# A change to a kernel

A Trainium2 kernel in Tile for eight cores. Each change is traced through the code before it is run; then its result is given, and at the end why.

## The inputs

From the reference program:

~~~python
kernel_name = 'mk_seq_preln_d2_jaxref_r4_d866c9'
~~~

The reference program's inputs, by name, type and shape, before any split over the cores:

~~~text
L0_attn_x: bfloat16 [16, 512, 256]
L0_attn_w_qkv: bfloat16 [256, 768]
L0_attn_b_qkv: bfloat16 [768]
L0_attn_w_out: bfloat16 [256, 256]
L0_attn_b_out: bfloat16 [256]
L0_ffn_U1: bfloat16 [256, 64]
L0_ffn_V1: bfloat16 [64, 1024]
L0_ffn_b1: bfloat16 [1024]
L0_ffn_U2: bfloat16 [1024, 64]
L0_ffn_V2: bfloat16 [64, 256]
L0_ffn_b2: bfloat16 [256]
L1_attn_Wqkv: bfloat16 [16, 48]
L1_attn_bqkv: bfloat16 [48]
L1_attn_Wr: bfloat16 [256, 256]
L1_attn_br: bfloat16 [256]
L1_ffn_w_up: bfloat16 [1024, 256]
L1_ffn_w_down: bfloat16 [256, 1024]
~~~

## The kernel

This version passes the check below. Parts that the changes do not touch are left out, as marked.

~~~python
import numpy as np
from concourse import mybir
from concourse.kernels.custom_comms.operand import get_peer_info
from concourse.libnrt import ArmIdentity
F32 = mybir.dt.float32
BF = mybir.dt.bfloat16
ACT = mybir.ActivationFunctionType
ALU = mybir.AluOpType
AX = mybir.AxisListType
# ... lines 10 to 30 stand in the diff
    def run(self, *streams):
        live = []
        def start(gen, serial, t, prio):
            st = [gen, serial, t, None, t, False, prio]
            if advance(st):
                live.append(st)
        def advance(st):
            while True:
                try:
                    r = next(st[0])
                except StopIteration:
                    return False
# ... lines 43 to 49 stand in the diff
                    grant(st, r)
                elif r[0] == "pipe":
                    st[5] = r[1]
                    if not r[1]:
                        st[2] = max(st[2], st[4])
                elif r[0] == "unlock":
                    self.held[r[1]] -= 1
                    self.done["free", r[1]] = st[2]
                elif r[0] == "done":
                    self.done[r[1]] = self.last if not st[1] else st[4]
                else:
                    start(r[1], r[2], self.last if not st[1] else st[4], st[6] + 0.1)
        def grant(st, r):
            if r[0] == "lock":
# ... lines 64 to 70 stand in the diff
            clk = {}
            pen = 0
            for e, c in st[3]:
                eng = e[0]
                if eng == "A" and len(e) > 1 and self.table not in (None, e):
                    c += 1.28
                    pen = SWITCH
# ... lines 78 to 83 left out
        while live:
            moved = False
            cand = []
            for st in live:
# ... lines 88 to 96 left out
                cand.append((*plan(st), st))
# ... lines 98 to 100 left out
            first = min(c[0] for c in cand) + WINDOW
            b, t, clk, st = max((c for c in cand if c[0] <= first), key=lambda c: (c[3][6], -c[0]))
            self.clk.update(clk)
            for e, c in st[3]:
                if e[0] == "A" and len(e) > 1:
# ... lines 106 to 116 left out
def ac(n, k=1, psum=True):
    return k * (0.055 if psum else 0.095) + n * 0.000833
def dv(n, k=1, rate=1):
    return k * 0.067 + n / 960 / rate
class K:
    def __init__(self, tc, ins, outs):
        self.tc, self.nc, self.ins, self.out = tc, tc.nc, ins, outs[0]
    def load(self):
        nc, ins, cp = self.nc, self.ins, self.cp
        sp, ac = nc.sync, nc.scalar
# ... lines 127 to 141 left out
        ident = nc.inline_tensor(np.eye(128, dtype=np.float32), name="ident_c")
        self.idf = cp.tile([128, 128], F32, name="idf")
        self.ident = cp.tile([128, 128], BF, name="ident")
        ldx(0, 0, sp)
        ac.dma_start(out=self.idf[:], in_=ident[:, :])
# ... lines 147 to 150 left out
        ac.dma_start(out=self.bq0[:], in_=ins["L0_attn_b_qkv"][:].partition_broadcast(128))
# ... lines 152 to 154 left out
        self.wdT = cp.tile([128, 8, 256], BF, name="wdT")
        sp.dma_start_transpose(out=self.wuT[:], in_=ins["L1_ffn_w_up"][:, :])
        sp.dma_start_transpose(out=self.wdT[:], in_=ins["L1_ffn_w_down"][:, :])
        self.mhalf = cp.tile([128, 4], F32, name="mhalf")
        nc.gpsimd.memset(self.mhalf[:], -0.5)
        self.phalf = cp.tile([128, 4], F32, name="phalf")
        nc.gpsimd.memset(self.phalf[:], 0.5)
        self.ones1 = cp.tile([1, 512], BF, name="ones1")
        nc.gpsimd.memset(self.ones1[:], 1.0)
        self.QK = {s: cp.tile([128, 4, 2, 16, 32], BF, name=f"QK{s}") for s in range(2)}
# ... lines 165 to 176 left out
        self.V = {}
# ... lines 178 to 180 left out
        self.QT = {s: cp.tile([128, 4, 2, 512], BF, name=f"QT{s}") for s in range(2)}
        self.AT = {s: cp.tile([128, 4, 256], BF, name=f"AT{s}") for s in range(2)}
        xt = {s: cp.tile([128, 4, 256], F32, name=f"X{s}") for s in range(2)}
        self.X = {(k, s): xt[s] for k in range(3) for s in range(2)}
        self.xnT = {s: cp.tile([128, 2, 512], BF, name=f"xnT{s}") for s in range(2)}
        self.atT = {s: cp.tile([128, 2, 512], BF, name=f"atT{s}") for s in range(2)}
        self.PT = {s: cp.tile([65, 512], BF, name=f"PT{s}") for s in range(2)}
        self.QTT = {s: cp.tile([65, 512], BF, name=f"QTT{s}") for s in range(2)}
        self.H = {s: self.QK[s][:].rearrange("p a b c d -> p (a b c d)").rearrange("p (f n) -> p f n", f=8) for s in range(2)}
# ... lines 190 to 196 left out
    def load2(self):
        nc, ins, cp = self.nc, self.ins, self.cp
        sp = nc.sync
# ... lines 200 to 215 left out
        self.U1 = mat("L0_ffn_U1", 256, 64)
        self.V1 = cp.tile([65, 1024], BF, name="V1")
        sp.dma_start(out=self.V1[0:64, :], in_=ins["L0_ffn_V1"][:, :])
        sp.dma_start(out=self.V1[64:65, :], in_=ins["L0_ffn_b1"][:].rearrange("(o n) -> o n", o=1))
        self.U2 = mat("L0_ffn_U2", 1024, 64)
        self.V2 = cp.tile([65, 256], BF, name="V2")
        sp.dma_start(out=self.V2[0:64, :], in_=ins["L0_ffn_V2"][:, :])
        sp.dma_start(out=self.V2[64:65, :], in_=ins["L0_ffn_b2"][:].rearrange("(o n) -> o n", o=1))
# ... lines 224 to 227 left out
        for qk in range(2):
# ... lines 229 to 238 left out
            for r2 in range(2):
                t = cp.tile([128, 128], BF, name=f"bd{qk}{r2}")
                nc.gpsimd.memset(t[:], 0.0)
                for hh in range(4):
                    sp.dma_start(
                        out=t[64 * r2 + 16 * hh:64 * r2 + 16 * hh + 16, 32 * hh:32 * hh + 16],
                        in_=W[:, 16 * qk:16 * qk + 16],
                    )
                self.bd[qk, r2] = t
        self.bdv = cp.tile([128, 128], BF, name="bdv")
        nc.gpsimd.memset(self.bdv[:], 0.0)
        for h in range(8):
            sp.dma_start(out=self.bdv[16 * h:16 * h + 16, 16 * h:16 * h + 16], in_=W[:, 32:48])
        self.bv = cp.tile([128, 16], BF, name="bv")
        sp.dma_start(out=self.bv[:], in_=bq[32:48].partition_broadcast(128))
        self.Wr = mat("L1_attn_Wr", 256, 256)
        self.br = row("L1_attn_br", 256)
    def qk_ones(self, s):
        self.nc.gpsimd.memset(self.QK[s][:, :, 0, :, 16:32], 0.25)
        self.nc.gpsimd.memset(self.QK[s][:, :, 1, :, 16:32], 1.0)
    def tern_sum(self):
        nc = self.nc
        self.tsum = self.cp.tile([128, 2], F32, name="tsum")
        for i, w in enumerate((self.wuT, self.wdT)):
# ... lines 263 to 266 left out
    def tern(self):
        nc, cp = self.nc, self.cp
        ps = self.ps.tile([128, 512], F32, name="mm", tag="mm")
        nc.tensor.matmul(ps[:, 0:2], lhsT=self.onesf[:], rhs=self.tsum[:], start=True, stop=True)
        thr = cp.tile([128, 2], F32, name="thr")
        nthr = cp.tile([128, 2], F32, name="nthr")
        nc.vector.tensor_scalar(thr[:], ps[:, 0:2], 0.5 / (1024 * 256), None, op0=ALU.mult)
        nc.vector.tensor_scalar(nthr[:], ps[:, 0:2], -0.5 / (1024 * 256), None, op0=ALU.mult)
        neg = self.y[:].rearrange("p a b -> p (a b)")
        for i, w in enumerate((self.wuT, self.wdT)):
            wf = w[:].rearrange("p a b -> p (a b)")
            nc.vector.tensor_scalar(neg, wf, nthr[:, i:i + 1], None, op0=ALU.is_lt)
# ... lines 279 to 284 stand in the diff
        n = b - a
        mv = wk.tile([128, 4, 2], F32, name="mv", tag="mv", bufs=4)
        st = wk.tile([128, 4, 6], F32, name="st", tag="st", bufs=4)
        yield ("pipe", True)
        for it in range(a, b):
            yield [("V", 0.34)]
            nc.vector.bn_stats(st[:, it - a, :], src(it))
        yield ("pipe", False)
        yield [("V", 0.08 * n)]
        for it in range(a, b):
            nc.vector.bn_aggr(mv[:, it - a, :], st[:, it - a, :])
        rs = wk.tile([128, 4], F32, name="rs", tag="rs", bufs=4)
        if act:
            yield [("Ars", 0.1)]
            nc.scalar.activation(rs[:, 0:n], mv[:, 0:n, 1], ACT.Abs_reciprocal_sqrt, bias=self.eps[:, 0:1])
        else:
            yield [("P", 0.4 + n * 0.24 * (1 if extra is None else 2))]
            nc.gpsimd.tensor_scalar(rs[:, 0:n], mv[:, 0:n, 1], 1e-5, None, op0=ALU.add)
            nc.gpsimd.tensor_tensor(rs[:, 0:n], rs[:, 0:n], self.mhalf[:, 0:n], op=ALU.pow)
            if extra is not None:
                a_ = self.rms(mv, rs, n)
                yield [("V", 0.6)]
                rs = extra(a_, rs, n)
        nb = wk.tile([128, 4], F32, name="nb", tag="nb", bufs=4)
        yield [("V", 0.08)]
        nc.vector.scalar_tensor_tensor(
# ... lines 311 to 339 stand in the diff
        nc.gpsimd.tensor_tensor(a[:, 0:n], mv[:, 0:n, 1], self.phalf[:, 0:n], op=ALU.pow)
        nc.gpsimd.tensor_tensor(a[:, 0:n], a[:, 0:n], rs[:, 0:n], op=ALU.mult)
        return a
    def qkv0(self, s, fast=False):
        nc, wk = self.nc, self.wk
        if fast:
            nc.gpsimd.tensor_scalar(
                self.bq0[:, 256:512], self.bq0[:, 256:512], -2.0, 0.0, op0=ALU.mult, op1=ALU.add
            )
# ... lines 349 to 365 stand in the diff
                        start=kt == 0, stop=fast and kt == 1,
                    )
                if not fast:
# ... lines 369 to 390 stand in the diff
                if fast and qk == 0:
# ... lines 392 to 403 stand in the diff
            for qk, o in ((0, 16), (1, 19)):
                n_, l_ = nrm[:, :, 16 * qk:16 * qk + 16], lo[:, :, 16 * qk:16 * qk + 16]
                sl = [QK[:, :, qk, :, o + j] for j in range(3)]
                if step == 0:
                    nc.vector.tensor_copy(sl[0], n_)
                elif step == 1:
                    nc.vector.tensor_tensor(l_, n_, sl[0], op=ALU.subtract)
                elif step == 2:
# ... lines 412 to 434 stand in the diff
        (384, ((3, 3, 1), (2, 2, 2))),
    )
    BASE = (0, 384, 896, 1280)
    OFF = {
        (1, 1): 0, (0, 0): 128, (0, 1): 256, (0, 2): 384, (0, 3): 512, (1, 2): 640, (1, 3): 768,
        (3, 3): 896, (2, 2): 1024, (2, 3): 1152,
    }
    CS = ((0,), (1, 2))
    def sc_mm(self, t, s, g, hh, c, rows):
        QT, r0 = self.QT[s], 32 * hh
        off = 0
        for jb, q0, nq in self.CH[c][1]:
            w = 128 * nq
            self.nc.tensor.matmul(
                t[:, off:off + w],
                lhsT=QT[r0:r0 + rows, g, 1, 128 * jb:128 * jb + 128],
                rhs=QT[r0:r0 + rows, g, 0, 128 * q0:128 * q0 + w],
                start=off == 0, stop=True, skip_group_check=True,
            )
            off += w
    def newP(self, l, s, g):
        self.P[l, s, g] = self.pp.tile([128, 4, 1280], BF, name="P", tag="P")
    def dens(self):
        nc = self.nc
        todo = [(s, g, c, hh) for s in range(2) for g in range(4) for c in range(3) for hh in range(4)]
        ahead = []
        def issue():
            s, g, c, hh = todo[len(ahead)]
            t = self.sp.tile([128, 512], F32, name="sc", tag="den", bufs=2)
            self.sc_mm(t, s, g, hh, c, 22)
            ahead.append(t)
        for i, (s, g, c, hh) in enumerate(todo):
            while len(ahead) < min(i + 2, len(todo)):
                s2, g2 = todo[len(ahead)][0:2]
                if len(ahead) > i and ("QT", s2, g2) not in self.w.done:
                    break
                yield ("need", ("QT", s2, g2), 0.2)
                issue()
            n = self.CH[c][0]
            yield [("Ars", ac(n))]
            if (0, s, g) not in self.P:
                self.newP(0, s, g)
            nc.scalar.activation(
                self.P[0, s, g][:, hh, self.BASE[c]:self.BASE[c + 1]], ahead[i][:, 0:n], ACT.Abs_reciprocal_sqrt,
                bias=self.eps[:, 1:2],
# ... lines 480 to 491 stand in the diff
            self.sc_mm(t, s, g, hh, c, 16)
            ahead.append(t)
        for i, (s, g, half, c, hh) in enumerate(todo):
            yield ("need", ("D", s, g, c), 0.2)
            while len(ahead) < min(i + 3, len(todo)) and ("QT", todo[len(ahead)][0], todo[len(ahead)][1]) in self.w.done:
                issue()
            n = self.CH[c][0]
            P = self.P[0, s, g]
            yield [("V", dv(n))]
            v = P[:, hh, self.BASE[c]:self.BASE[c + 1]]
            nc.vector.tensor_tensor(v, ahead[i][:, 0:n], v, op=ALU.mult)
            if (c, hh) not in ((0, 2), (2, 2)):
                continue
            a, b = (0, 384) if half == 0 else (384, 1280)
            yield [("V", dv(1536, 1, 2) if half == 0 else dv(2688, 1, 2))]
            if half:
                v = P[:, 3, a:b]
                nc.gpsimd.tensor_tensor(v, v, v, op=ALU.mult)
                v = P[:, 0:3, a:b]
            else:
                v = P[:, :, a:b]
            nc.vector.tensor_tensor(v, v, v, op=ALU.mult)
            yield [("V", dv(1536 if half == 0 else 2688, 1, 4))]
            nc.vector.tensor_scalar(v, v, SMAX * 4, None, op0=ALU.min)
            yield ("done", ("T", s, g, half, 0))
            if half:
                v = P[:, 3, a:b]
# ... lines 519 to 526 stand in the diff
        v = P[:, :, o:o + 256]
        nc.gpsimd.affine_select(
            out=v, in_=v, pattern=[[0, 8], [1, 128]], compare_op=ALU.is_gt if strict else ALU.is_ge,
            fill=1.0 if strict else 0.0, base=0, channel_multiplier=-1,
        )
    def pv(self, l, s, g, half):
        nc, wk = self.nc, self.wk
        yield [("P", 1.25)]
        self.diag(self.P[l, s, g], half, l == 1)
        if l == 1:
            for e in (2, 4)[1 - s:]:
                yield ("need", ("V1", s, e), 0.2)
        yield ("lock", "O")
        yield [("T", 0.4 + 0.6 * half)]
        V = self.V[l, s]
        O = self.op.tile([128, 2, 4, 17], F32, name="O", tag="O")
        first = True
        if l == 1:
            for i in range(2):
                it = 2 * half + i
                for jb in range(it + 1, 4):
                    nc.tensor.matmul(
                        O[:, i, :, :].rearrange("p h d -> p (h d)"), lhsT=self.onesP[:],
                        rhs=V[:, jb, 4 * g:4 * g + 4, :].rearrange("p h d -> p (h d)"),
                        start=first, stop=True, skip_group_check=True,
                    )
                    first = False
        for hh in range(4):
            h = 4 * g + hh
            P = self.P[l, s, g][:, hh, :]
            for i in range(2):
                it = 2 * half + i
                for jb in range(it + 1):
                    o = self.OFF[jb, it]
                    nc.tensor.matmul(
                        O[:, i, hh, :], lhsT=P[:, o:o + 128], rhs=V[:, jb, h, :],
                        start=first, stop=True, skip_group_check=True,
# ... lines 564 to 566 left out
        rl = self.norm(O, s, g, 2 * half, 2)
        nc.gpsimd.tensor_scalar(
            self.ok[:, 8 * l + 4 * s + g, 8 * half:8 * half + 8], rl[:, 0:2, :].rearrange("p a b -> p (a b)"),
            1.0 / LIMIT, None, op0=ALU.is_ge,
        )
        yield ("unlock", "O")
        yield ("done", ("pv", l, s, g, half))
    def norm(self, O, s, g, a, n):
        nc, wk = self.nc, self.wk
        rl = wk.tile([128, 4, 4], F32, name="rl", tag="rl", bufs=3)
        nc.vector.reciprocal(rl[:, 0:n, :], O[:, :, :, 16])
        nc.vector.tensor_tensor(
            self.AT[s][:, a:a + n, 64 * g:64 * g + 64].rearrange("p t (h d) -> p t h d", d=16), O[:, :, :, 0:16],
            rl[:, 0:n, :].unsqueeze(3).to_broadcast([128, n, 4, 16]), op=ALU.mult,
        )
        return rl
    def ex(self, s, g, half):
        nc = self.nc
        for k in range(1 + half):
            yield ("need", ("T", s, g, half, k if half else 1), 0.15)
            P = self.P[0, s, g]
            v = P[:, 2 * k:2 * k + 2, 384:1280] if half else P[:, :, 0:384]
            yield [("Aexp", ac(1536 if half == 0 else 1792, 1, False))]
            nc.scalar.activation(v, v, ACT.Exp, scale=0.25, bias=self.shift[:])
# ... lines 591 to 622 stand in the diff
        return self.oproj(s, self.Wr, self.br, self.X[1, s], self.X[2, s], halves)
    def up(self, s, its, mm, act, tab):
        nc = self.nc
        H = self.H[s]
# ... lines 627 to 719 stand in the diff
        def extra(a, rs, n):
            nc.vector.tensor_scalar(a[:, 0:n], a[:, 0:n], 1e-8, None, op0=ALU.add)
            nc.vector.reciprocal(a[:, 0:n], a[:, 0:n])
            nc.vector.tensor_tensor(a[:, 0:n], a[:, 0:n], rs[:, 0:n], op=ALU.mult)
            return a
        yield from self.ln(lambda it: X[:, it, :], s, extra, its=its)
        H = self.H[s]
        def mm(dst, f, c, n, st):
            for kt in range(2):
                nc.tensor.matmul(
                    dst, lhsT=self.wuT[:, kt, 128 * f:128 * f + 128], rhs=self.xnT[s][:, kt, c:c + n],
                    start=st and kt == 0, stop=kt == 1, skip_group_check=True,
                )
        yield from self.up(s, its, mm, ACT.Gelu, "Ag1")
        for it in range(*its):
            yield ("spawn", self.down(s, it), True)
# ... lines 736 to 765 stand in the diff
        QT, V = self.QT[s], self.V[l, s]
        for g in range(4):
            O = self.op.tile([128, 4, 4, 17], F32, name="O", tag="O")
            first = True
            for it in range(4):
                w = 128 * (it + 1)
                nk = w if l == 0 else 512
                for hh in range(4):
                    r0 = 32 * hh
                    t = self.sp.tile([128, 512], F32, name="sc", tag="dd", bufs=3)
                    nc.tensor.matmul(
                        t[:, 0:w], lhsT=QT[r0:r0 + 16, g, 0, 128 * it:w], rhs=QT[r0:r0 + 16, g, 1, 0:w],
# ... lines 778 to 780 left out
                    if l == 0:
                        t2 = self.sp.tile([128, 512], F32, name="sc", tag="den", bufs=2)
                        nc.tensor.matmul(
                            t2[:, 0:w], lhsT=QT[r0:r0 + 22, g, 0, 128 * it:w], rhs=QT[r0:r0 + 22, g, 1, 0:w],
# ... lines 785 to 787 left out
                        nc.scalar.activation(R[:, 0:w], t2[:, 0:w], ACT.Abs_reciprocal_sqrt, bias=self.eps[:, 1:2])
                        nc.vector.tensor_tensor(S[:, 0:w], t[:, 0:w], R[:, 0:w], op=ALU.mult)
                        nc.vector.tensor_tensor(S[:, 0:w], S[:, 0:w], S[:, 0:w], op=ALU.mult)
# ... lines 791 to 800 left out
                    nc.vector.tensor_reduce(out=m[:], in_=S[:, 0:nk], axis=AX.X, op=ALU.max)
                    nm = sl.tile([128, 1], F32, name="nm", tag="nm")
                    nc.vector.tensor_scalar(nm[:], m[:], -0.25, None, op0=ALU.mult)
                    P = sl.tile([128, 512], BF, name="Pb", tag="Pb")
                    nc.scalar.activation(P[:, 0:nk], S[:, 0:nk], ACT.Exp, scale=0.25, bias=nm[:])
                    pt = self.ps.tile([128, 4, 128], BF, name="tp", tag="mm")
                    for jb in range(nk // 128):
                        nc.tensor.transpose(pt[:, jb, :], P[:, 128 * jb:128 * jb + 128], self.ident[:])
                    PT = sl.tile([128, 4, 128], BF, name="PTs", tag="PTs")
# ... lines 810 to 829 left out
    def flag(self):
        nc, wk = self.nc, self.wk
        okm = wk.tile([128, 1], F32, name="okm", bufs=1)
        nc.vector.tensor_reduce(out=okm[:], in_=self.ok[:].rearrange("p a b -> p (a b)"), axis=AX.X, op=ALU.min)
        ps = self.ps.tile([128, 512], F32, name="mm", tag="mm")
# ... lines 835 to 843 left out
    def send(self, cc, sem, s, its):
# ... lines 845 to 874 left out
    def flags(self, cc, sem):
        nc, wk = self.nc, self.wk
# ... lines 877 to 879 left out
        fm = wk.tile([1, 1], F32, name="fm", bufs=1)
        nc.vector.tensor_reduce(out=fm[:], in_=self.fls[:].rearrange("p a b -> p (a b)"), axis=AX.X, op=ALU.min)
        self.fi = self.cp.tile([1, 1], mybir.dt.int32, name="fi")
        nc.vector.tensor_copy(self.fi[:], fm[:])
    def again(self, rv):
        nc, tc = self.nc, self.tc
        with tc.If(rv < TRIG), tc.sbuf_pool(name="ev", bufs=1) as ev:
            with tc.sbuf_pool(name="sl", bufs=2) as self.sl:
                self.redo()
            every = ev.tile([128, 8, 2048], BF, name="every")
            mine = self.y[:].rearrange("p t d -> p (t d)")
            with tc.collective(replica_groups=[list(range(8))], shared_outs=[every[:]], sems=1) as cc:
# ... lines 892 to 895 left out
    def exps(self, order):
        for s, g, half in order:
            yield from self.ex(s, g, half)
    def att1(self, s, its, cs):
        half = its[0] // 2
        for g in range(4):
            for e in (2, 4)[1 - s:its[1] // 2]:
# ... lines 903 to 910 stand in the diff
        halves = range(its[0] // 2, its[1] // 2)
        for h in halves:
            for g in range(4):
                yield ("need", ("pv", 0, s, g, h), 0.2)
        yield from self.oproj0(s, halves)
        yield from self.ffn0(s, its)
        cs = [c for h in halves for c in self.CS[h]]
        yield ("spawn", self.att1(s, its, cs), False)
        yield from self.qkv1(s, its)
    def chain1(self, s, its):
        halves = range(its[0] // 2, its[1] // 2)
        for h in halves:
            for g in range(4):
                yield ("need", ("pv", 1, s, g, h), 0.2)
        yield from self.oproj1(s, halves)
        yield ("need", "tern", 0)
        yield from self.ffn1(s, its)
        for it in range(*its):
            yield ("need", ("y", s, it), 0.1)
        yield [("P", 0.1)]
        self.send(self.cc, self.cc.sems[s + its[0] // 2], s, its)
    def terns(self):
        yield ("need", ("D", 1, 3, 2), 0.0)
        yield [("A", 3.6)]
        self.tern_sum()
        yield ("need", ("pv", 1, 0, 0, 0), 0.0)
        yield [("V", 3.0)]
        self.tern()
        yield ("done", "tern")
    def flagss(self):
        for s in range(2):
            for g in range(4):
                for h in range(2):
                    yield ("need", ("pv", 1, s, g, h), 3.0)
        yield [("V", 0.4)]
        self.flags(self.cc, self.cc.sems[3])
# ... lines 947 to 957 stand in the diff
            w.run(
                (self.qkv0(0, True), True, 3.2, 9),
                (self.qkv0(1), True, 5.2, 8),
                (self.chain0(0, W), True, 0, 7.8),
                (self.chain0(1, A), True, 0, 7.7),
# ... lines 963 to 967 left out
                (self.chain1(1, A), True, 0, 6),
                (self.chain1(1, B), True, 0, 8.6),
                (self.terns(), True, 0, 1),
                (self.flagss(), True, 0, 2),
            )
# ... lines 973 to 978 stand in the diff
            tc.psum_pool(name="ps", bufs=2) as self.ps,
            tc.psum_pool(name="sp", bufs=2) as self.sp,
            tc.psum_pool(name="op", bufs=1) as self.op,
        ):
          with tc.sbuf_pool(name="pp", bufs=9) as self.pp:
# ... lines 984 to 989 left out
~~~

## The check

Each version is built for the chip and then run in the instruction-level simulator with its race detector on. The run must end, and the outputs must be finite and agree with the reference within bounds. A version can fail by a data race, a semaphore race, a deadlock, NaN or inf, wrong values, a read of memory that it has not written, or a refusal by the build. The simulator fills memory that was never written with NaN and refuses most reads of bytes that still belong to an earlier tile. Tile gives a tile its slot at its first write; tiles of one tag take their slots in the order in which the code first writes them, while other ready work may be reordered; a deadlock over slots is found when the kernel is built. The race detector takes semaphore waits and drains, with what follows from them, as order. Queue order serves between TensorE's matmuls and transposes, except in the row-tile case below; on another engine it does not order a compute instruction's write after an earlier compute instruction's read, whatever the distance. It also counts as data races, when nothing orders them, two engines on one PSUM bank and 32-partition quadrant, reads included; two matmuls from different row tiles of one tiling mode into one bank and quadrant; and two Pool instructions in which different Q7 cores both read or both write the same 16 partitions, the cores being counted from each operand's start partition. A wait on an engine's compute instruction covers its earlier compute instructions. Most reads of SBUF or PSUM bytes last written under another tensor's name are refused, padding included.

## Change 1, to the kernel above

~~~diff
--- before.py
+++ after.py
@@ -10,21 +10,25 @@
 SEQ = ("core_a", "core_b", "hbm")
 def input_shard_spec():
     return {"L0_attn_x": (SEQ, None, None)}
-SWITCH = 0.5
-WINDOW = 0.4
+SWITCH = 2
+WINDOW = 0.3
 SHIFT = 87.0
 SMAX = 174.0
 TRIG = 128
+BUFS = {"mm": 2, "den": 2, "dd": 3}
 MANUAL = {mybir.EngineType.Activation, mybir.EngineType.PE, mybir.EngineType.DVE}
 LIMIT = float(np.exp(SMAX - SHIFT - 0.5))
 class Weave:
-    def __init__(self):
+    def __init__(self, banks):
         self.clk = {}
         self.done = {}
         self.table = None
         self.held = {}
-        self.cap = {"O": 1, "mm": 1, "dd": 2}
+        self.cap = {"O": 1}
+        self.banks = banks
     def blocked(self, r):
+        if r[0] == "bank":
+            return not self.banks
         if r[0] == "lock":
             return self.held.get(r[1], 0) >= self.cap[r[1]]
         return r[1] not in self.done
@@ -43,7 +47,7 @@
                 if isinstance(r, list):
                     st[3] = r
                     return True
-                if r[0] in ("need", "lock"):
+                if r[0] in ("need", "lock", "bank"):
                     if self.blocked(r):
                         st[3] = r
                         return True
@@ -64,7 +68,7 @@
                 self.held[r[1]] = self.held.get(r[1], 0) + 1
                 if self.cap[r[1]] == 1:
                     st[2] = max(st[2], self.done.get(("free", r[1]), 0.0))
-            else:
+            elif r[0] == "need":
                 st[2] = max(st[2], self.done[r[1]] + r[2])
         def plan(st):
             t = st[2]
@@ -279,6 +283,22 @@
             nc.vector.scalar_tensor_tensor(
                 out=wf, in0=wf, scalar=thr[:, i:i + 1], in1=neg, op0=ALU.is_gt, op1=ALU.subtract
             )
+    def pieces(self, jobs):
+        held = []
+        n = 0
+        jobs = list(jobs)
+        while n < len(jobs) or held:
+            while n < len(jobs) and (not held or (len(held) < 2 and self.banks)):
+                yield ("bank",)
+                shape, dtype, pre, post = jobs[n]
+                tag = self.banks.pop()
+                p = (self.ps if tag == "mm" else self.sp).tile(shape, dtype, name="bk", tag=tag, bufs=BUFS[tag])
+                yield from pre(p)
+                held.append((p, tag, post))
+                n += 1
+            p, tag, post = held.pop(0)
+            yield from post(p)
+            self.banks.insert(0, tag)
     def ln(self, src, s, extra=None, act=False, its=(0, 4)):
         nc, wk = self.nc, self.wk
         a, b = its
@@ -311,29 +331,31 @@
             out=nb[:, 0:n], in0=mv[:, 0:n, 0], scalar=-1.0, in1=rs[:, 0:n], op0=ALU.mult, op1=ALU.mult
         )
         xn = wk.tile([128, 4, 256], BF, name="xn", tag="xn", bufs=2)
-        for half in range(n // 2):
-            yield ("lock", "mm")
-            yield ("pipe", True)
-            pt = self.ps.tile([128, 2, 2, 128], BF, name="tp", tag="mm")
-            for i2 in (1, 0):
-                k = 2 * half + i2
-                it = a + k
-                yield [("A", 0.3) if i2 and act else ("P", 0.55) if i2 else ("V", 0.3), ("T", 0.25)]
-                if i2 and act:
-                    nc.scalar.activation(
-                        xn[:, it, :], src(it), ACT.Identity, scale=rs[:, k:k + 1], bias=nb[:, k:k + 1]
-                    )
-                else:
-                    (nc.gpsimd if i2 else nc.vector).tensor_scalar(
-                        xn[:, it, :], src(it), rs[:, k:k + 1], nb[:, k:k + 1], op0=ALU.mult, op1=ALU.add
-                    )
-                for kt in range(2):
-                    nc.tensor.transpose(pt[:, kt, i2, :], xn[:, it, 128 * kt:128 * kt + 128], self.ident[:])
-            c = 128 * a + 256 * half
-            yield ("pipe", False)
-            yield [("V", 0.4)]
-            nc.vector.tensor_copy(self.xnT[s][:, :, c:c + 256], pt[:].rearrange("p k i c -> p k (i c)"))
-            yield ("unlock", "mm")
+        yield ("pipe", True)
+        for k in (1, 0, 3, 2)[:n]:
+            it = a + k
+            yield [("A", 0.3) if k % 2 and act else ("P", 0.55) if k % 2 else ("V", 0.3)]
+            if k % 2 and act:
+                nc.scalar.activation(xn[:, it, :], src(it), ACT.Identity, scale=rs[:, k:k + 1], bias=nb[:, k:k + 1])
+            else:
+                (nc.gpsimd if k % 2 else nc.vector).tensor_scalar(
+                    xn[:, it, :], src(it), rs[:, k:k + 1], nb[:, k:k + 1], op0=ALU.mult, op1=ALU.add
+                )
+        yield ("pipe", False)
+        def job(half):
+            def pre(pt):
+                yield [("T", 0.5)]
+                for i2 in range(2):
+                    for kt in range(2):
+                        nc.tensor.transpose(
+                            pt[:, kt, i2, :], xn[:, a + 2 * half + i2, 128 * kt:128 * kt + 128], self.ident[:]
+                        )
+            def post(pt):
+                c = 128 * a + 256 * half
+                yield [("V", 0.36)]
+                nc.vector.tensor_copy(self.xnT[s][:, :, c:c + 256], pt[:].rearrange("p k i c -> p k (i c)"))
+            return [128, 2, 2, 128], BF, pre, post
+        yield from self.pieces(job(h) for h in range(n // 2))
     def rms(self, mv, rs, n):
         nc = self.nc
         a = self.wk.tile([128, 4], F32, name="ra", tag="ra", bufs=2)
@@ -349,17 +371,9 @@
         yield from self.ln(lambda it: self.x[:, 4 * s + it, :], s, act=fast)
         nrm = wk.tile([128, 4, 32], F32, name="nrm", tag="nrm", bufs=2)
         QK, V = self.QK[s], self.V[0, s]
-        sqs = {}
-        def reduce(it):
-            nc.vector.tensor_reduce(
-                out=nrm[:, it, :], in_=sqs[it][:].rearrange("p q h d -> p (q h) d"), axis=AX.X, op=ALU.add
-            )
-        yield ("pipe", True)
-        for it in range(4):
-            for c, (o, n) in enumerate(((0, 512), (512, 256))):
-                yield [("T", n * 0.0018), ("V", 0.35 * (2 - c))] if fast else [
-                    ("T", n * 0.003), *([] if c else [("V", 0.35)]), ("A", 0.27)]
-                p = self.ps.tile([128, 512], F32, name="mm", tag="mm")
+        def job(it, c, o, n):
+            def pre(p):
+                yield [("T", n * (0.0018 if fast else 0.003))]
                 for kt in range(2):
                     nc.tensor.matmul(
                         p[:, 0:n], lhsT=self.xnT[s][:, kt, 128 * it:128 * it + 128], rhs=self.wqkv[:, kt, o:o + n],
@@ -369,22 +383,32 @@
                     nc.tensor.matmul(
                         p[:, 0:n], lhsT=self.ones1[:, 0:128], rhs=self.bqkv[:, o:o + n], start=False, stop=True
                     )
+            def post(p):
                 pv = p[:, 0:n].rearrange("p (h d) -> p h d", d=16)
                 bv = self.bq0[:, o:o + n].rearrange("p (h d) -> p h d", d=16)
                 if c == 0 and fast:
+                    yield [("V", 0.7)]
                     nc.vector.tensor_tensor(QK[:, it, 0, :, 0:16], pv[:, 0:16, :], bv[:, 0:16, :], op=ALU.add)
                     nc.vector.scalar_tensor_tensor(
                         out=QK[:, it, 1, :, 0:16], in0=pv[:, 16:32, :], scalar=-2.0, in1=bv[:, 16:32, :],
                         op0=ALU.mult, op1=ALU.add,
                     )
                 elif c == 0:
+                    yield [("V", 0.35)]
                     nc.vector.tensor_copy(QK[:, it, 0, :, 0:16], pv[:, 0:16, :])
+                    yield [("A", 0.27)]
                     nc.scalar.mul(QK[:, it, 1, :, 0:16], pv[:, 16:32, :], -2.0)
                 elif fast:
+                    yield [("V", 0.35)]
                     nc.vector.tensor_tensor(V[:, it, :, 0:16], pv[:, 0:16, :], bv[:, 0:16, :], op=ALU.add)
                 else:
+                    yield [("A", 0.27)]
                     nc.scalar.copy(V[:, it, :, 0:16], pv[:, 0:16, :])
-            sq = sqs[it] = wk.tile([128, 2, 16, 16], F32, name="sq", tag="sq", bufs=2)
+                if c == 0:
+                    yield ("spawn", norms(it), True)
+            return [128, 512], F32, pre, post
+        def norms(it):
+            sq = wk.tile([128, 2, 16, 16], F32, name="sq", tag="sq", bufs=2)
             yield [("P", 0.65)] if fast else [("P", 1.3)]
             for qk in range(2):
                 v = QK[:, it, qk, :, 0:16]
@@ -392,12 +416,14 @@
                     nc.scalar.activation(sq[:, qk, :, :], v, ACT.Square)
                 else:
                     nc.gpsimd.tensor_tensor(sq[:, qk, :, :], v, v, op=ALU.mult)
-            if it:
-                yield [("V", 0.6)]
-                reduce(it - 1)
-        yield ("pipe", False)
-        yield [("V", 0.6)]
-        reduce(3)
+            yield [("V", 0.6)]
+            nc.vector.tensor_reduce(
+                out=nrm[:, it, :], in_=sq[:].rearrange("p q h d -> p (q h) d"), axis=AX.X, op=ALU.add
+            )
+            yield ("done", ("nrm", s, it))
+        yield from self.pieces(job(it, c, o, n) for it in range(4) for c, (o, n) in enumerate(((0, 512), (512, 256))))
+        for it in range(4):
+            yield ("need", ("nrm", s, it), 0.1)
         lo = wk.tile([128, 4, 32], F32, name="lo", tag="lo", bufs=2)
         yield [("V", 1.2)]
         for step in range(4):
@@ -412,23 +438,25 @@
                     nc.vector.tensor_copy(sl[1], l_)
                 else:
                     nc.vector.tensor_tensor(sl[2], l_, sl[1], op=ALU.subtract)
-        yield ("pipe", True)
-        for g in range(4):
-            alt = not fast or g % 2
-            yield [("T", 0.9), ("A", 0.9) if alt else ("V", 0.6)]
-            pt = self.ps.tile([128, 2, 512], BF, name="tp", tag="mm")
-            for qk in range(2):
-                for it in range(4):
-                    nc.tensor.transpose(
-                        pt[:, qk, 128 * it:128 * it + 128],
-                        QK[:, it, qk, 4 * g:4 * g + 4, :].rearrange("p h d -> p (h d)"), self.ident[:],
-                    )
-            if alt:
-                nc.scalar.copy(self.QT[s][:, g, :, :], pt[:])
-            else:
-                nc.vector.tensor_copy(self.QT[s][:, g, :, :], pt[:])
-            yield ("done", ("QT", s, g))
-        yield ("pipe", False)
+        def tjob(g):
+            def pre(pt):
+                yield [("T", 0.9)]
+                for qk in range(2):
+                    for it in range(4):
+                        nc.tensor.transpose(
+                            pt[:, qk, 128 * it:128 * it + 128],
+                            QK[:, it, qk, 4 * g:4 * g + 4, :].rearrange("p h d -> p (h d)"), self.ident[:],
+                        )
+            def post(pt):
+                alt = not fast or g % 2
+                yield [("A", 0.9) if alt else ("V", 0.6)]
+                if alt:
+                    nc.scalar.copy(self.QT[s][:, g, :, :], pt[:])
+                else:
+                    nc.vector.tensor_copy(self.QT[s][:, g, :, :], pt[:])
+                yield ("done", ("QT", s, g))
+            return [128, 2, 512], BF, pre, post
+        yield from self.pieces(tjob(g) for g in range(4))
     CH = (
         (384, ((1, 1, 1), (0, 0, 2))),
         (512, ((0, 2, 2), (1, 2, 2))),
@@ -480,12 +508,11 @@
             )
             if hh == 3:
                 yield ("done", ("D", s, g, c))
+        self.banks += ["den"] * 2
     def dotss(self, order):
         nc = self.nc
         todo = [(s, g, half, c, hh) for s, g, half in order for c in self.CS[half] for hh in (3, 0, 1, 2)]
         ahead = []
-        yield ("lock", "dd")
-        yield ("lock", "dd")
         def issue():
             s, g, half, c, hh = todo[len(ahead)]
             t = self.sp.tile([128, 512], F32, name="sc", tag="dd", bufs=3)
@@ -519,8 +546,7 @@
                 yield [("V", dv(896, 1, 4))]
                 nc.vector.tensor_scalar(v, v, SMAX * 4, None, op0=ALU.min)
             yield ("done", ("T", s, g, half, 1))
-        yield ("unlock", "dd")
-        yield ("unlock", "dd")
+        self.banks += ["dd"] * 3
     def diag(self, P, half, strict):
         nc = self.nc
         o = 896 * half
@@ -591,32 +617,41 @@
         yield ("spawn", self.pv(0, s, g, half), True)
     def oproj(self, s, w, b, src, dst, halves=(0, 1)):
         nc = self.nc
-        for half in halves:
-            yield [("T", 0.45), ("V", 0.4)]
-            pt = self.ps.tile([128, 2, 2, 128], BF, name="tp", tag="mm")
-            for i2 in range(2):
-                for kt in range(2):
-                    nc.tensor.transpose(
-                        pt[:, kt, i2, :], self.AT[s][:, 2 * half + i2, 128 * kt:128 * kt + 128], self.ident[:]
-                    )
-            nc.vector.tensor_copy(
-                self.atT[s][:, :, 256 * half:256 * half + 256], pt[:].rearrange("p k i c -> p k (i c)")
-            )
-            yield [("T", 1.5), ("V", 0.6)]
-            p = self.ps.tile([128, 2, 256], F32, name="mm", tag="mm")
-            for i2 in range(2):
-                it = 2 * half + i2
-                for kt in range(2):
+        def tjob(half):
+            def pre(pt):
+                yield [("T", 0.5)]
+                for i2 in range(2):
+                    for kt in range(2):
+                        nc.tensor.transpose(
+                            pt[:, kt, i2, :], self.AT[s][:, 2 * half + i2, 128 * kt:128 * kt + 128], self.ident[:]
+                        )
+            def post(pt):
+                yield [("V", 0.36)]
+                nc.vector.tensor_copy(
+                    self.atT[s][:, :, 256 * half:256 * half + 256], pt[:].rearrange("p k i c -> p k (i c)")
+                )
+            return [128, 2, 2, 128], BF, pre, post
+        def job(half):
+            def pre(p):
+                yield [("T", 1.5)]
+                for i2 in range(2):
+                    it = 2 * half + i2
+                    for kt in range(2):
+                        nc.tensor.matmul(
+                            p[:, i2, :], lhsT=self.atT[s][:, kt, 128 * it:128 * it + 128], rhs=w[:, kt, :],
+                            start=kt == 0 and i2 == 0, stop=False, skip_group_check=True,
+                        )
                     nc.tensor.matmul(
-                        p[:, i2, :], lhsT=self.atT[s][:, kt, 128 * it:128 * it + 128], rhs=w[:, kt, :],
-                        start=kt == 0 and i2 == 0, stop=False, skip_group_check=True,
-                    )
-                nc.tensor.matmul(
-                    p[:, i2, :], lhsT=self.ones1[:, 0:128], rhs=b[:], start=False, stop=True, skip_group_check=True
+                        p[:, i2, :], lhsT=self.ones1[:, 0:128], rhs=b[:], start=False, stop=True, skip_group_check=True
+                    )
+            def post(p):
+                yield [("V", 0.6)]
+                nc.vector.tensor_tensor(
+                    dst[:, 2 * half:2 * half + 2, :], p[:], src[:, 2 * half:2 * half + 2, :], op=ALU.add
                 )
-            nc.vector.tensor_tensor(
-                dst[:, 2 * half:2 * half + 2, :], p[:], src[:, 2 * half:2 * half + 2, :], op=ALU.add
-            )
+            return [128, 2, 256], F32, pre, post
+        yield from self.pieces(tjob(h) for h in halves)
+        yield from self.pieces(job(h) for h in halves)
     def oproj0(self, s, halves=(0, 1)):
         return self.oproj(s, self.wo, self.bo, self.x[:, 4 * s:4 * s + 4, :], self.X[0, s], halves)
     def oproj1(self, s, halves=(0, 1)):
@@ -627,93 +662,114 @@
         n = 128 * (its[1] - its[0])
         c = 128 * its[0]
         k = 512 // n
-        yield ("pipe", True)
-        for f0 in range(0, 8, k):
-            yield [("T", 0.45), (tab, ac(512))]
-            p = self.ps.tile([128, 512], F32, name="mm", tag="mm")
-            for i in range(k):
-                mm(p[:, n * i:n * i + n], f0 + i, c, n, i == 0)
-            nc.scalar.activation(H[:, f0:f0 + k, c:c + n], p[:].rearrange("p (k n) -> p k n", n=n), act)
-        yield ("pipe", False)
+        def job(f0):
+            def pre(p):
+                yield [("T", 0.45)]
+                for i in range(k):
+                    mm(p[:, n * i:n * i + n], f0 + i, c, n, i == 0)
+            def post(p):
+                yield [(tab, ac(512))]
+                nc.scalar.activation(H[:, f0:f0 + k, c:c + n], p[:].rearrange("p (k n) -> p k n", n=n), act)
+            return [128, 512], F32, pre, post
+        yield from self.pieces(job(f0) for f0 in range(0, 8, k))
     def ffn0(self, s, its=(0, 4)):
         nc = self.nc
         X = self.X[0, s]
         yield from self.ln(lambda it: X[:, it, :], s, its=its)
         n, c = 128 * (its[1] - its[0]), 128 * its[0]
-        yield [("T", 0.9 * n / 512), ("V", dv(n))]
-        p = self.ps.tile([128, 512], F32, name="mm", tag="mm")
-        for kt in range(2):
-            nc.tensor.matmul(
-                p[0:64, 0:n], lhsT=self.U1[:, kt, :], rhs=self.xnT[s][:, kt, c:c + n], start=kt == 0, stop=kt == 1
-            )
-        nc.vector.tensor_copy(self.PT[s][0:64, c:c + n], p[0:64, 0:n])
         H = self.H[s]
+        def down0(p):
+            yield [("T", 0.9 * n / 512)]
+            for kt in range(2):
+                nc.tensor.matmul(
+                    p[0:64, 0:n], lhsT=self.U1[:, kt, :], rhs=self.xnT[s][:, kt, c:c + n], start=kt == 0, stop=kt == 1
+                )
+        def evac0(p):
+            yield [("V", dv(n))]
+            nc.vector.tensor_copy(self.PT[s][0:64, c:c + n], p[0:64, 0:n])
+        yield from self.pieces([([128, 512], F32, down0, evac0)])
         def mm(dst, f, c, n, st):
             nc.tensor.matmul(
                 dst, lhsT=self.V1[:, 128 * f:128 * f + 128], rhs=self.PT[s][:, c:c + n], start=st, stop=True,
                 skip_group_check=True,
             )
         yield from self.up(s, its, mm, ACT.Gelu_apprx_tanh, "Ag0")
-        yield [("T", 2.0 * n / 512), ("V", dv(n))]
-        p = self.ps.tile([128, 512], F32, name="mm", tag="mm")
-        for f in range(8):
-            nc.tensor.matmul(
-                p[0:64, 0:n], lhsT=self.U2[:, f, :], rhs=H[:, f, c:c + n], start=f == 0, stop=f == 7
-            )
-        nc.vector.tensor_copy(self.QTT[s][0:64, c:c + n], p[0:64, 0:n])
-        for half in range(its[0] // 2, its[1] // 2):
-            yield [("T", 0.6), ("V", 0.6)]
-            p = self.ps.tile([128, 2, 256], F32, name="mm", tag="mm")
-            for i2 in range(2):
-                it = 2 * half + i2
+        def down1(p):
+            yield [("T", 2.0 * n / 512)]
+            for f in range(8):
                 nc.tensor.matmul(
-                    p[:, i2, :], lhsT=self.QTT[s][:, 128 * it:128 * it + 128], rhs=self.V2[:],
-                    start=i2 == 0, stop=True, skip_group_check=True,
+                    p[0:64, 0:n], lhsT=self.U2[:, f, :], rhs=H[:, f, c:c + n], start=f == 0, stop=f == 7
                 )
-            nc.vector.tensor_tensor(
-                self.X[1, s][:, 2 * half:2 * half + 2, :], p[:], X[:, 2 * half:2 * half + 2, :], op=ALU.add
-            )
+        def evac1(p):
+            yield [("V", dv(n))]
+            nc.vector.tensor_copy(self.QTT[s][0:64, c:c + n], p[0:64, 0:n])
+        yield from self.pieces([([128, 512], F32, down1, evac1)])
+        def job(half):
+            def pre(p):
+                yield [("T", 0.5)]
+                for i2 in range(2):
+                    it = 2 * half + i2
+                    nc.tensor.matmul(
+                        p[:, i2, :], lhsT=self.QTT[s][:, 128 * it:128 * it + 128], rhs=self.V2[:],
+                        start=i2 == 0, stop=True, skip_group_check=True,
+                    )
+            def post(p):
+                yield [("V", 0.6)]
+                nc.vector.tensor_tensor(
+                    self.X[1, s][:, 2 * half:2 * half + 2, :], p[:], X[:, 2 * half:2 * half + 2, :], op=ALU.add
+                )
+            return [128, 2, 256], F32, pre, post
+        yield from self.pieces(job(h) for h in range(its[0] // 2, its[1] // 2))
     def qkv1(self, s, its=(0, 4)):
         nc = self.nc
         X = self.X[1, s]
         n, c = 128 * (its[1] - its[0]), 128 * its[0]
         yield from self.ln(lambda it: X[:, it, :], s, its=its)
-        yield ("pipe", True)
-        for g in range(4):
-            for qk in range(2):
-                yield [("T", 0.3), ("V", dv(n))]
-                p = self.ps.tile([128, 512], F32, name="mm", tag="mm")
+        V = self.V[1, s]
+        def job(g, qk):
+            def pre(p):
+                yield [("T", 0.3)]
                 nc.tensor.matmul(
                     p[:, 0:n], lhsT=self.bd[qk, g % 2][:], rhs=self.xnT[s][:, g // 2, c:c + n], start=True, stop=True
                 )
+            def post(p):
+                yield [("V", dv(n))]
                 nc.vector.tensor_scalar(self.QT[s][:, g, qk, c:c + n], p[:, 0:n], self.bb[qk][:], None, op0=ALU.add)
-            yield ("done", ("QT1", s, g, its[1]))
-        V = self.V[1, s]
-        for it in range(*its):
-            yield [("T", 0.25), ("V", 0.35)]
-            p = self.ps.tile([128, 512], F32, name="mm", tag="mm")
-            for kt in range(2):
-                nc.tensor.matmul(
-                    p[:, 128 * kt:128 * kt + 128], lhsT=self.xnT[s][:, kt, 128 * it:128 * it + 128], rhs=self.bdv[:],
-                    start=kt == 0, stop=True, skip_group_check=True,
+                if qk:
+                    yield ("done", ("QT1", s, g, its[1]))
+            return [128, 512], F32, pre, post
+        def vjob(it):
+            def pre(p):
+                yield [("T", 0.25)]
+                for kt in range(2):
+                    nc.tensor.matmul(
+                        p[:, 128 * kt:128 * kt + 128], lhsT=self.xnT[s][:, kt, 128 * it:128 * it + 128],
+                        rhs=self.bdv[:], start=kt == 0, stop=True, skip_group_check=True,
+                    )
+            def post(p):
+                yield [("V", 0.35)]
+                nc.vector.tensor_tensor(
+                    V[:, it, :, 0:16], p[:, 0:256].rearrange("p (h d) -> p h d", d=16),
+                    self.bv[:].unsqueeze(1).to_broadcast([128, 16, 16]), op=ALU.add,
                 )
-            nc.vector.tensor_tensor(
-                V[:, it, :, 0:16], p[:, 0:256].rearrange("p (h d) -> p h d", d=16),
-                self.bv[:].unsqueeze(1).to_broadcast([128, 16, 16]), op=ALU.add,
-            )
-        yield ("pipe", False)
+            return [128, 512], F32, pre, post
+        yield from self.pieces(
+            [job(g, qk) for g in range(4) for qk in range(2)] + [vjob(it) for it in range(*its)]
+        )
         yield ("done", ("V1", s, its[1]))
-    def sc1(self, s, g, c):
+    def sc1(self, s, g, cs):
         nc = self.nc
         P = self.P[1, s, g]
-        n = self.CH[c][0]
-        for hh in range(4):
-            yield [("T", 0.15), ("Aexp", ac(n))]
-            k = self.k1 = (self.k1 + 1) % 5
-            tag = ("dd", "den")[k % 2]
-            t = self.sp.tile([128, 512], F32, name="sc", tag=tag, bufs=(3, 2)[k % 2])
-            self.sc_mm(t, s, g, hh, c, 16)
-            nc.scalar.activation(P[:, hh, self.BASE[c]:self.BASE[c + 1]], t[:, 0:n], ACT.Exp, scale=0.25)
+        def job(c, hh):
+            n = self.CH[c][0]
+            def pre(t):
+                yield [("T", 0.2)]
+                self.sc_mm(t, s, g, hh, c, 16)
+            def post(t):
+                yield [("Aexp", ac(n))]
+                nc.scalar.activation(P[:, hh, self.BASE[c]:self.BASE[c + 1]], t[:, 0:n], ACT.Exp, scale=0.25)
+            return [128, 512], F32, pre, post
+        yield from self.pieces(job(c, hh) for c in cs for hh in range(4))
     def ffn1(self, s, its=(0, 4)):
         nc, wk = self.nc, self.wk
         X = self.X[2, s]
@@ -736,30 +792,30 @@
     def down(self, s, it):
         nc, wk = self.nc, self.wk
         X, H = self.X[2, s], self.H[s]
-        yield ("lock", "dd")
-        yield [("T", 1.9)]
-        p = self.sp.tile([128, 512], F32, name="sc", tag="dd", bufs=3)
-        for f in range(8):
-            hb = H[:, f, 128 * it:128 * it + 128]
-            nc.tensor.matmul(p[:, 0:256], lhsT=hb, rhs=self.wdT[:, f, :], start=f == 0, stop=f == 7,
-                             skip_group_check=True)
-            nc.tensor.matmul(p[:, 256:384], lhsT=hb, rhs=hb, start=False, stop=f == 7, skip_group_check=True)
-        junk = wk.tile([128, 128], F32, name="junk", tag="junk", bufs=2)
-        ss = wk.tile([128, 1], F32, name="ss", tag="ss", bufs=2)
-        r = wk.tile([128, 1], F32, name="rr", tag="rr", bufs=2)
-        yield [("V", 0.5)]
-        nc.vector.tensor_tensor(junk[:], p[:, 256:384], self.idf[:], op=ALU.mult)
-        nc.vector.tensor_reduce(out=ss[:], in_=junk[:], axis=AX.X, op=ALU.add)
-        nc.vector.tensor_scalar(r[:], ss[:], 1.0 / 1024, None, op0=ALU.mult)
-        yield [("P", 0.6)]
-        nc.gpsimd.tensor_tensor(r[:], r[:], self.phalf[:, 0:1], op=ALU.pow)
-        yield [("V", 0.5)]
-        nc.vector.tensor_scalar(r[:], r[:], 1e-8, None, op0=ALU.add)
-        nc.vector.reciprocal(r[:], r[:])
-        nc.vector.scalar_tensor_tensor(
-            out=self.y[:, 4 * s + it, :], in0=p[:, 0:256], scalar=r[:], in1=X[:, it, :], op0=ALU.mult, op1=ALU.add
-        )
-        yield ("unlock", "dd")
+        def pre(p):
+            yield [("T", 1.9)]
+            for f in range(8):
+                hb = H[:, f, 128 * it:128 * it + 128]
+                nc.tensor.matmul(p[:, 0:256], lhsT=hb, rhs=self.wdT[:, f, :], start=f == 0, stop=f == 7,
+                                 skip_group_check=True)
+                nc.tensor.matmul(p[:, 256:384], lhsT=hb, rhs=hb, start=False, stop=f == 7, skip_group_check=True)
+        def post(p):
+            junk = wk.tile([128, 128], F32, name="junk", tag="junk", bufs=2)
+            ss = wk.tile([128, 1], F32, name="ss", tag="ss", bufs=2)
+            r = wk.tile([128, 1], F32, name="rr", tag="rr", bufs=2)
+            yield [("V", 0.5)]
+            nc.vector.tensor_tensor(junk[:], p[:, 256:384], self.idf[:], op=ALU.mult)
+            nc.vector.tensor_reduce(out=ss[:], in_=junk[:], axis=AX.X, op=ALU.add)
+            nc.vector.tensor_scalar(r[:], ss[:], 1.0 / 1024, None, op0=ALU.mult)
+            yield [("P", 0.6)]
+            nc.gpsimd.tensor_tensor(r[:], r[:], self.phalf[:, 0:1], op=ALU.pow)
+            yield [("V", 0.5)]
+            nc.vector.tensor_scalar(r[:], r[:], 1e-8, None, op0=ALU.add)
+            nc.vector.reciprocal(r[:], r[:])
+            nc.vector.scalar_tensor_tensor(
+                out=self.y[:, 4 * s + it, :], in0=p[:, 0:256], scalar=r[:], in1=X[:, it, :], op0=ALU.mult, op1=ALU.add
+            )
+        yield from self.pieces([([128, 512], F32, pre, post)])
         yield ("done", ("y", s, it))
     def attn_max(self, l, s):
         nc, sl = self.nc, self.sl
@@ -903,8 +959,7 @@
                 yield ("need", ("QT1", s, g, e), 0.3)
             if (1, s, g) not in self.P:
                 self.newP(1, s, g)
-            for c in cs:
-                yield from self.sc1(s, g, c)
+            yield from self.sc1(s, g, cs)
             for h in range(its[0] // 2, its[1] // 2):
                 yield ("spawn", self.pv(1, s, g, h), True)
     def chain0(self, s, its):
@@ -947,11 +1002,10 @@
     def body(self):
         G = range(4)
         A, B, W = (0, 2), (2, 4), (0, 4)
-        self.k1 = 0
         self.load2()
         outs = [*(t[:, :, :] for t in self.stage.values()), self.fls[:]]
         with self.tc.collective(replica_groups=[list(range(8))], shared_outs=outs, sems=4) as self.cc:
-            w = self.w = Weave()
+            w = self.w = Weave(self.banks)
             w.clk["P"] = 11.5
             o0 = [(0, g, h) for g in G for h in (0, 1)]
             o1 = [(1, g, h) for h in (0, 1) for g in G]
@@ -973,6 +1027,7 @@
     def run(self):
         tc, nc = self.tc, self.nc
         self.P = {}
+        self.banks = ["mm", "mm"]
         with (
             tc.sbuf_pool(name="cp", bufs=1) as self.cp,
             tc.sbuf_pool(name="wk", bufs=2) as self.wk,
~~~

### Trace

1. The hunks, in order.
   - Constants: `SWITCH`, `WINDOW`, new `BUFS`; `Weave` takes `banks`; `cap` keeps only "O".
   - `advance`/`grant`: a "bank" request is added.
   - `pieces`: new; it takes a tag from `banks`, makes a PSUM tile, runs `pre`, later `post`, and gives the tag back.
   - `ln`: normalises all of `xn`, then transposes through `pieces`; the "mm" lock goes.
   - `qkv0`: jobs; squares move to spawned `norms(it)`; QT transposes become `tjob`.
   - `dens`, `dotss`: add "den" twice and "dd" three times to `banks`; the "dd" locks go.
   - `oproj`, `up`, `ffn0`, `qkv1`, `sc1`, `down`: pre/post jobs.
   - `att1` passes `cs`; `k1` goes; `run` sets `self.banks = ["mm", "mm"]`.

2. Constants and Weave. `SWITCH` and `WINDOW` alter only which stream is emitted next. The emission order changes, so the data order must come from "need" or from sequence inside a generator. `blocked` for "bank" is `not self.banks`. `grant` has `elif r[0] == "need"`, so ("bank",) never indexes `r[1]`. The names "mm" and "dd" leave `cap`; the printed code has no remaining lock on them, only `yield ("lock", "O")`.

3. One list or two? `Weave(self.banks)` stores the object made in `run`, and `self.banks += ["den"] * 2` extends a list in place and rebinds the same object. Pieces and Weave therefore see the same list.

4. `pieces` by hand, eight jobs, banks ["mm","mm"]. Trip 1: nothing held, ("bank",) passes, pop leaves ["mm"], `pre` 0 runs. If the list is still non-empty, job 1 is taken with two held. Then `post` 0, `insert(0, tag)`, and job 2 is taken. Last trip: `n == len(jobs)`, the remaining posts drain. A stream that already holds a bank asks only after testing `self.banks`, with no suspension between the test and the pop. Can streams wait in a ring? A stream waits for a bank only when it holds none, and no `pre` or `post` contains "need" or "lock". Every holder thus reaches its return. The resumption of a blocked stream is partly left out (lines 88 to 96).

5. Slots against tags. `BUFS` gives mm 2, den 2, dd 3: with `op` at 1 that is 8 banks, the PSUM total per the Trainium skill's PSUM page. The shapes are at most 2 KiB: [128, 512] F32 is 2048 bytes, [128, 2, 512] BF is 2048, [128, 2, 2, 128] BF is 1024. `banks` holds each tag exactly as many times as it has slots. "den" enters after the last `dens` activation, because the activation is emitted before the loop ends; "dd" enters after the last `dotss` product. So a piece's slot was given back by a reader already emitted.

6. Who takes a PSUM slot outside the count? `tern` makes `self.ps.tile([128, 512], F32, name="mm", tag="mm")` without popping, and `flag` likewise. If both "mm" tags are held when `tern` runs, its matmul waits for an older tile's `post`, which is emitted later. Does that close a cycle? The `post` depends on its own `pre`, which came earlier on PE, and not on `tern`. Unless code order is forced, other ready work may be reordered past the waiting matmul. If code order were forced on DVE (the use of `MANUAL` is left out), a cycle would need no "mm" slot able to come free ahead of `tern`'s vector work. A score tile's `post` is on ACT: `nc.scalar.activation(P[:, hh, ...` and could free its slot even then. By then seven tags circulate, so both "mm" being in DVE hands at that instant is a narrow case. This stays a residual risk and not a proved fault.

7. `ln`. For its=(2, 4), n=2: k runs 1, 0, writing `xn[:, 3]` and `xn[:, 2]`; `pre` reads `xn[:, a + 2 * half + i2]` = 2, 3. For n=4: k = 1, 0, 3, 2 writes all four. `xnT` columns are c = 128·a + 256·half: 256 to 511 for (2, 4). Readers follow the `yield from`. `xn` has two slots, and without the lock three chains could write before the first transposes. The third write then waits for the transposes of one of the two tiles, which need their own `xn` and a counted bank. It is a delay unless the slot order of their PSUM tag or a forced queue order adds an edge back to the third write, which the printed lines do not show.

8. `qkv0`. `post` for c == 0 writes both halves of QK columns 0:16 and only then spawns `norms(it)`, which reads them. `nrm[:, it, :]` is written by four streams; `yield ("need", ("nrm", s, it), 0.1)` for it = 0..3 precedes `lo` and the split, so `nrm` is whole. `sq` has two slots: a third square waits for a reduce whose inputs are already emitted. The GpSimd squares read SBUF only; PSUM is read by VectorE and ScalarE alone, as the skill's PSUM page requires.
   V[0, s] is complete before `tjob`, so before any ("QT", s, g) and before `pv`. `tjob` reads QK after step 3 of the split, and "done" QT comes after the copy in `post`.

9. Accumulation bits. `sc_mm` uses `start=off == 0` over all 128 partitions, clearing the bank; the later offsets find clear bits and overwrite. `up` starts at i == 0 only, and the later blocks find clear bits. In `down` the second group has `start=False` after the first cleared the bank. `vjob` and `oproj` keep the same form. With each tile a whole bank, no other group clears these bits, whichever tag it gets.

10. Row tiles. `lhsT=QT[r0:r0 + rows` with r0 = 0, 32, 64, 96 means different row tiles. Each (c, hh) job has its own tile, hence its own bank. Reuse of a bank comes after the release, which depends on the ACT or DVE read of the earlier scores; that read waited for the earlier matmul. So two row tiles do not meet in one bank.

11. Remaining jobs. `oproj` drains the atT copies before the second `pieces` reads them. `ffn0` runs down0, `up`, down1 and the final job in four successive `pieces`, so PT and QTT are written before they are read. `qkv1` posts leave in FIFO order, so ("QT1", ...) after qk = 1 follows the qk = 0 write. H overlays QK, but chain0 waits for all its `pv`, long after the QT transposes. `att1` waits for QT1, and `pv` for ("V1", s, e). `down` reads `p` through the whole `post` and returns the bank only afterwards; y is announced after that. The closures take half, g, qk and f0 as arguments, so no late binding occurs.

12. Weighing. Data edges hold on every printed path, bank counts equal the slots, and the flags and row tiles keep to one bank per tile. The riskiest new access is the uncounted "mm" tile of `tern` beside two held pieces: a build deadlock if order is forced. If order is not forced, it is likely closed, since the holders' posts depend on their own `pre`, which came earlier. The forecast is that the version passes, with deadlock as the likeliest way to be wrong.

Verdict before the run: it passes the check (chance of passing: 68 in 100).

### Result

The version passed the check.

## Why change 1 passed

A near version read memory that it had not written, or went out of bounds:

~~~text
concourse.bass_interp.WorkerFailure: Worker process crashed during simulation: 1 (exit code 1), 2 (exit code 1), 3 (exit code 1), 4 (exit code 1), 5 (exit code 1), 6 (exit code 1), 7 (exit code 1), 8 (exit code 1)
Worker 1 raised RuntimeError: Attempt to read data for sbuf tensor atT1_165 (id: 36) accessed memory that's uninitialized
(The other workers' errors are in this exception's `raised`, and on stderr.)
~~~

From that version to this one:

~~~diff
--- before.py
+++ after.py
@@ -11,6 +11,6 @@
 def input_shard_spec():
     return {"L0_attn_x": (SEQ, None, None)}
-SWITCH = 0.5
-WINDOW = 0.4
+SWITCH = 2
+WINDOW = 0.3
 SHIFT = 87.0
 SMAX = 174.0
@@ -651,5 +651,6 @@
                 )
             return [128, 2, 256], F32, pre, post
-        yield from self.pieces([f(h) for f in (tjob, job) for h in halves])
+        yield from self.pieces(tjob(h) for h in halves)
+        yield from self.pieces(job(h) for h in halves)
     def oproj0(self, s, halves=(0, 1)):
         return self.oproj(s, self.wo, self.bo, self.x[:, 4 * s:4 * s + 4, :], self.X[0, s], halves)
~~~

The place most easily broken is the lookahead in `pieces`: while `len(held) < 2 and self.banks`, the next job's `pre` is emitted before the earlier job's `post`. That is safe only if no `pre` in one call reads what a still-held `post` writes.

In `oproj`, `post` of `tjob(half)` copies into `self.atT[s]`, and `pre` of `job(half)` reads it as `lhsT`. Two calls keep the order: `yield from self.pieces(tjob(h) for h in halves)` returns only when `held` is empty, so every copy is emitted before the first matmul.

The near version used one call over `[f(h) for f in (tjob, job) for h in halves]`. With two halves the list is tjob, tjob, job, job, and each copy still precedes its reader. With one half, as in `chain0(1, A)`, it is tjob, job: given a second free bank, the matmuls are emitted before the copy. Tile takes dependencies in emission order, so such a read has no earlier write to wait for. The message, uninitialized `atT1_165`, fits stream 1, the one printed running `chain0` by half; the call is likely that one, since the message names only the tensor. The deciding rule comes from the code; the message confirms it. `SWITCH` and `WINDOW` differ as well, but in the printed lines they only weigh which stream is emitted next: they can change whether a second bank is free, while the split into two calls removes the early read whatever the banks.

On a chip. No chip run of this version is shown, and a pass in the simulator leaves that open.

The trace in hindsight. Step 11 decided it: "drains the atT copies before the second `pieces` reads them". Step 4 had counted the two-held trip that makes this matter, but step 12 named `tern` as the riskiest access instead of this one.

Recounted: eight PSUM banks (2 + 2 + 3 + 1), seven of them as tags, and `xn` indices 3 and 2 for its=(2, 4).

Step 6 rested on the left-out use of `MANUAL`, and its "By then seven tags circulate" on an emission order that is not printed, since "dd" enters only when `dotss` ends. The pass settles its deadlock doubt over `tern` for this schedule, and step 7's over `xn`.

To carry over. When sequential stages are turned into jobs with lookahead, check with the shortest job list that no job's `pre` reads what the preceding job's `post` has yet to write; put such stages in separate calls.
